# A change to a kernel

A Trainium2 kernel in raw Bass. Each change is traced through the code before it is run; then its result is given, and at the end why.

## The inputs

From the reference program:

~~~python
kernel_name = 'mk_macaron_d1_jaxref_r4_1d1b89'
~~~

The reference program's inputs, by name, type and shape:

~~~text
L0_attn_x: float32 [4, 1024, 256]
L0_attn_Wq: float32 [256, 256]
L0_attn_Wk: float32 [256, 256]
L0_attn_Wv: float32 [256, 256]
L0_attn_Wa: float32 [256, 512]
L0_attn_Wg: float32 [256, 256]
L0_attn_Wo: float32 [256, 256]
L0_attn_ln1_scale: float32 [256]
L0_attn_ln1_bias: float32 [256]
L0_attn_W1: float32 [256, 1024]
L0_attn_b1: float32 [1024]
L0_attn_W2: float32 [1024, 256]
L0_attn_b2: float32 [256]
L0_attn_ln2_scale: float32 [256]
L0_attn_ln2_bias: float32 [256]
L0_ffn_gate_w: float32 [256, 8]
L0_ffn_gate_b: float32 [8]
L0_ffn_w1: float32 [8, 256, 1024]
L0_ffn_b1: float32 [8, 1024]
L0_ffn_w2: float32 [8, 1024, 256]
L0_ffn_b2: float32 [8, 256]
~~~

## The kernel

This version passes the check below. Parts that the changes do not touch are left out, as marked.

~~~python
from contextlib import ExitStack
import concourse.bass as bass
from concourse import mybir
F32 = mybir.dt.float32
F32R = mybir.dt.float32r
BF16 = mybir.dt.bfloat16
I32 = mybir.dt.int32
ALU = mybir.AluOpType
ACT = mybir.ActivationFunctionType
AX = mybir.AxisListType.X
P = 128
BATCH, SEQ, D, F = 4, 1024, 256, 1024
N = BATCH * SEQ
NE, CAP = 8, 160
SLOTS = NE * CAP
KD, KF = D // P, F // P
NT = N // P
BT = 512
JT = BT // P
NB = N // BT
XB = 2
RB = 4
ST = SLOTS // P
BATCHES = (range(0, 2), range(2, 5), range(5, ST))
GE = 4
NG = NE // GE
GT = GE * CAP // P
GS = GE * CAP
QT = 2
QW = QT * P
RE, IM, KK, VV, GG, QQ = range(6)
NPR = 6
WE = KD * F + KF * D
# ... lines 34 to 38 left out
BIG = 8192.0
STEPS = (
# ... lines 41 to 47 stand in the diff
    (-2, "next_turn", 1), (-1, "up", 3), (1, "project", 1), (-1, "mix_norm", 1), (-1, "gelu", 3),
    (0, "tangent", 1), (-1, "split", 2), (-2, "logits", 1), (-1, "split", 3), (0, "phase", 0), (0, "gate", 0),
    (-1, "mix_turn", 1), (0, "rounding", 0), (-1, "down", 0), (1, "read", 1), (1, "project", 2),
    (0, "turns", 0), (1, "fold", 1), (-1, "out_stats", 0), (0, "turned_back", 0), (-1, "mix_split", 1),
# ... lines 52 to 58 stand in the diff
    (-2, "gelu", 7), (-1, "wo", 0), (-1, "load_quarter", 0), (-2, "split", 7), (-1, "mix_stats", 0),
    (-2, "down", 1), (-2, "out_stats", 1), (-1, "mix_norm", 0), (-1, "mix_turn", 0), (-1, "load_quarter", 1),
    (-1, "mix_split", 0), (-1, "up", 0), (-1, "gelu", 0), (-2, "out_norm", 1), (-1, "wo", 1), (-1, "up", 1),
    (-1, "gelu", 1), (-1, "split", 0), (-1, "mix_stats", 1), (-1, "up", 2), (-1, "up", 3), (-1, "split", 1),
    (-1, "gelu", 2), (-1, "split", 2), (-1, "mix_norm", 1), (-1, "gelu", 3), (-2, "next_norm", 1),
    (-1, "mix_turn", 1), (-1, "down", 0), (-1, "split", 3), (-1, "mix_split", 1), (-2, "next_turn", 1),
# ... lines 65 to 70 left out
class Chain:
    def __init__(self, eng, sem):
        self.eng, self.sem, self.base, self.n = eng, sem, 0, 0
# ... lines 74 to 77 left out
    def after(self, n=None):
        n = self.n if n is None else n
        self.eng.wait_ge(self.sem, self.base + n)
    def link(self, ins):
        self.step(ins)
        self.after()
# ... lines 84 to 87 left out
        self.par = c % 2
        self.turn = i + c // 2
# ... lines 90 to 103 left out
def norm_rows(nc, out, x, mean, rstd):
    return nc.vector.tensor_scalar(out, x, mean, rstd, ALU.subtract, ALU.mult)
def macaron_kernel(nc, x, wq, wk, wv, wa, wg, wo, ln1_s, ln1_b, w1, b1, w2, b2, ln2_s, ln2_b,
                   gate_w, gate_b, ew1, eb1, ew2, eb2, out):
    x_mid = nc.dram_tensor("x_mid", [N, D], F32, kind="Internal").ap()
    z_mid = nc.dram_tensor("z_mid", [N, D], F32, kind="Internal").ap()
    xf = x.rearrange("b s d -> (b s) d")
    outf = out.rearrange("b s d -> (b s) d")
    ctx = ExitStack()
    with ctx:
        def sb(name, shape, dt, c=ctx):
            return c.enter_context(nc.sbuf_tensor(name, shape, dt))
        cst = dict(
            ident=sb("ident", [P, P], F32), ident_r=sb("ident_r", [P, P], F32R),
            iota_p=sb("iota_p", [P, P], F32),
            before=sb("before", [P, P], F32),
# ... lines 120 to 126 left out
            gate_w=sb("gate_w_sb", [P, KD, NE], F32), gate_b=sb("gate_b_sb", [P, NE], F32),
            eb=sb("eb", [NE * KF, P], F32), eb2r=sb("eb2r", [NE * KD, P], F32),
            b1t=sb("b1t", [P, NE * KF], F32), b2t=sb("b2t", [P, NE * KD], F32),
# ... lines 130 to 135 stand in the diff
        w1_h, w1_l = sb("w1_h", [P, KD, F], F32R), sb("w1_l", [P, KD, F], F32R)
        w2_h, w2_l = sb("w2_h", [P, KF, D], F32R), sb("w2_l", [P, KF, D], F32R)
        ring0 = sb("ring0", [P, WE], F32)
        dense = dict(w_in_h=w_in_h, w_in_l=w_in_l, wo_h=wo_h, wo_l=wo_l, w1_h=w1_h, w1_l=w1_l,
# ... lines 140 to 151 stand in the diff
        sems = ctx.enter_context(Semaphores(nc))
        def sb(name, shape, dt):
            return ctx.enter_context(nc.sbuf_tensor(f"{name}_{turn}", shape, dt))
        def sem(name):
            return sems.new(f"{name}_{turn}")
        ring = [ring0] + [sb(f"ring{s}", [P, WE], F32) for s in range(1, GE)]
        xg = sb("xg", [P, ST, D], F32)
# ... lines 159 to 162 left out
        xo = sb("xo", [P, GT, D], F32)
        hot = sb("hot", [P, NT, P], BF16)
# ... lines 165 to 169 left out
        run = sb("run", [P, NE, NT], F32)
# ... lines 171 to 175 left out
        gate = sb("gate", [P, ST], F32)
        ids = [sb(f"ids{k}", [P, ST], F32) for k in range(3)]
        idx_g, idx_s = sb("idx_g", [P, ST], I32), sb("idx_s", [P, ST], I32)
        st = sb("st", [P, ST, 6], F32)
        mv = sb("mv", [P, ST, 2], F32)
        spare = sb("spare_v", [P, 1], F32)
# ... lines 182 to 193 stand in the diff
        raw_done = sem("raw_done")
        dve = sem("dve")
        gps = sem("gps")
        var_ready, rstd_ready, xn_ready = sem("var_ready"), sem("rstd_ready"), sem("xn_ready")
# ... lines 198 to 202 left out
        xg_in = [sem(f"xg_in{a}") for a in range(ST)]
# ... lines 204 to 208 left out
        otp_ready, xo_ready = sem("otp_ready"), sem("xo_ready")
        scattered = [sem(f"scattered{k}") for k in range(GT)]
# ... lines 211 to 256 left out
        def raw_view(n):
            shape = pieces[n][1].shape
            return xc[n % RB][:].rearrange("p a b -> p (a b)")[:, 0:shape[1] * shape[2]].rearrange(
                "p (k n) -> p k n", k=shape[1])
        @block.sync
        def _(sp):
            if first:
                sp.dma_start(cst["gate_w"][:], gate_w.rearrange("(k p) e -> p k e", p=P)).then_inc(gp_in, 16)
# ... lines 265 to 273 stand in the diff
                s = e % GE
                if e >= GE:
                    sp.wait_ge(down_ready, KD * (e - GE + 1))
                sp.dma_start(w1_of(s), ew1[e].rearrange("(k p) f -> p k f", p=P)).then_inc(w_in[s], 16)
# ... lines 278 to 289 stand in the diff
            if first:
                def put(t, pattern, base=0, rows=0):
                    own.step(nc.gpsimd.iota(t, pattern=pattern, base=base, channel_multiplier=rows,
                                            allow_small_or_imprecise_dtypes=True))
                own.step(nc.gpsimd.memset(cst["ident"][:], 0.0))
# ... lines 295 to 305 left out
                put(cst["tok_p"][:], [[0, 1]], rows=1)
                own.after()
                own.step(nc.gpsimd.affine_select(out=cst["ident"][:], in_=cst["ident"][:], compare_op=ALU.not_equal,
                                                 fill=1.0, base=0, pattern=[[-1, P]], channel_multiplier=1))
                own.step(nc.gpsimd.affine_select(out=cst["before"][:], in_=cst["before"][:], compare_op=ALU.is_gt,
                                                 fill=0.0, base=0, pattern=[[1, P]], channel_multiplier=-1))
# ... lines 312 to 324 stand in the diff
                        out=xg[:, a, :], out_offset=None, in_=src,
                        in_offset=bass.IndirectOffsetOnAxis(ap=idx_g[:, a:a + 1], axis=0)).then_inc(xg_in[a], 16)
            def gathered_rstd(n):
                c = slice(BATCHES[n][0], BATCHES[n][-1] + 1)
                pool.wait_ge(gvar_ready, n + 1)
                own.link(nc.gpsimd.tensor_tensor(rs[:, c], mv[:, c, 1], cst["eps_in"][:, c], ALU.add))
                nc.gpsimd.tensor_tensor(rs[:, c], rs[:, c], cst["minus_half"][:, c], ALU.pow).then_inc(grstd_ready, 1)
# ... lines 332 to 347 stand in the diff
            V = nc.vector
            if first:
                v.wait_ge(made, 1)
                own.link(V.tensor_copy(cst["ident_r"][:], cst["ident"][:]))
                v.wait_ge(bt_ready, 1)
                own.step(V.tensor_copy(cst["b1t"][:], bank[4][:, 0:NE * KF]))
                V.tensor_copy(cst["b2t"][:], bank[4][:, NE * KF:NE * (KF + KD)]).then_inc(bt_done, 1)
                def row_stats(n):
                    js = range(n % 2 * JT, (n % 2 + 1) * JT)
                    v.wait_ge(x_in[n % RB], 16 * (n // RB) + 16)
                    if n >= 2:
                        v.wait_ge(xn_ready, n - 1)
# ... lines 360 to 362 left out
                    for j in js:
                        ins = V.bn_aggr(mv[:, j, :], st[:, j, :])
                        if j < js[-1]:
                            own.step(ins)
                    ins.then_inc(var_ready, 1)
# ... lines 368 to 373 stand in the diff
                    ins.then_inc(xn_ready, 1)
                def row_logits(n):
                    v.wait_ge(lg_ready, n + 1)
                    lg = bank[2 + n % 2][:, 0:JT * NE].rearrange("p (j e) -> p j e", e=NE)
                    gb = cst["gate_b"][:].unsqueeze(1).to_broadcast([P, JT, NE])
                    V.tensor_tensor(cst["logits"][:, n * JT:(n + 1) * JT, :], lg, gb, ALU.add).then_inc(lg_done, 1)
# ... lines 380 to 386 left out
                v.wait_ge(lg_done, NB)
# ... lines 388 to 433 left out
            V.tensor_tensor(hot[:], cst["iota_p"][:].unsqueeze(1).to_broadcast([P, NT, P]),
                            row_f[:].unsqueeze(2).to_broadcast([P, NT, P]), ALU.is_equal).then_inc(hot_ready, 1)
# ... lines 436 to 446 left out
            for n, tiles in enumerate(BATCHES):
# ... lines 448 to 458 left out
                for a in tiles:
                    if a >= XB:
                        v.wait_ge(gtp_ready, a - XB + 1)
                    norm_rows(nc, xn[:, a % XB, :], xg[:, a, :], mv[:, a, 0:1],
                              rs[:, a:a + 1]).then_inc(gxn_ready, 1)
            for n, (_, hi, lo) in enumerate(pieces):
                v.wait_ge(raw_in[n % RB], 16 * (n // RB + 1))
                V.tensor_copy(hi, raw_view(n)).then_inc(raw_hi, 1)
# ... lines 467 to 482 stand in the diff
            act.wait_ge(shifted, 1)
            S.activation(r8[2], r8[0], ACT.Exp).then_inc(exped, 1)
            def turn_in(a):
                act.wait_ge(gtp_ready, a + 1)
                S.activation(xdt[:, :, a * P:(a + 1) * P],
                             bank[6 + a % 2][:, 0:KD * P].rearrange("p (k n) -> p k n", k=KD),
                             ACT.Copy).then_inc(xdt_ready, 1)
            def up(e):
# ... lines 491 to 507 left out
        def _(pe):
            T = nc.tensor
            ident = cst["ident"]
            if first:
                pe.wait_ge(made, 1)
                pe.wait_ge(gp_in, 64)
                T.transpose(bank[4][:, 0:NE * KF], cst["eb"][:], ident[0:NE * KF, 0:NE * KF])
                T.transpose(bank[4][:, NE * KF:NE * (KF + KD)], cst["eb2r"][:],
                            ident[0:NE * KD, 0:NE * KD]).then_inc(bt_ready, 1)
                pe.wait_ge(bt_done, 1)
                def row_turn(n):
                    pe.wait_ge(xn_ready, n + 1)
# ... lines 520 to 543 left out
            T.matmul(bank[3][:, NT * NE:2 * NT * NE], cst["ones"][:], m2, start=True, stop=True).then_inc(count_ready, 1)
# ... lines 545 to 557 left out
            def up(e):
# ... lines 559 to 571 left out
            def down(e):
# ... lines 573 to 576 left out
                for d in range(KD):
                    for m in range(KF):
                        ins = T.matmul(bank[4 + d][:, 0:CAP], w2_of(e % GE)[:, m, d * P:(d + 1) * P],
                                       hid[:, e % 2, m, :], start=m == 0, stop=m == KF - 1)
                    ins.then_inc(down_ready, 1)
# ... lines 582 to 588 stand in the diff
                for d in range(KD):
                    ins = T.transpose(bank[6 + a % 2][:, d * P:(d + 1) * P], eot[:, d, c], ident[:])
                ins.then_inc(otp_ready, 1)
            do = dict(turn_in=turn_in, up=up, down=down, turn_out=turn_out)
            for name, n in expert_steps():
                do[name](n)
def attention(nc, x_mid, z_mid, outf, bank, cst, dense, ring0, ew1, ew2, b1, b2, ln1_s, ln1_b, ln2_s, ln2_b):
    with ExitStack() as ctx:
        sems = ctx.enter_context(Semaphores(nc))
        def sb(name, shape, dt=F32):
            return ctx.enter_context(nc.sbuf_tensor(name, shape, dt))
        def sem(name):
            return sems.new(name)
# ... lines 602 to 608 stand in the diff
        qg = [sb(f"qg{k}", [P, KD, BT]) for k in range(2)]
# ... lines 610 to 616 stand in the diff
        yt_h = [sb(f"yt_h{k}", [P, KD, QW], F32R) for k in range(2)]
# ... lines 618 to 620 left out
        xo = sb("xq", [P, QT, D])
# ... lines 622 to 634 stand in the diff
        proj = bank[0:2]
        upb = bank[2:4]
# ... lines 637 to 648 stand in the diff
        squares, m2_ready, rho, signed = sem("squares"), sem("m2_ready"), sem("rho"), sem("signed")
        den_done, t_done = sem("den_done"), sem("t_done")
        turns, phi, rounded, frac, trig = sem("turns"), sem("phi"), sem("rounded"), sem("frac"), sem("trig")
        half_ready, ygf, ygh, yg_done = sem("half_ready"), sem("ygf"), sem("ygh"), sem("yg_done")
        wo_ready, o_attn_read = sem("wo_ready"), sem("o_attn_read")
        var = [sem(f"var{k}") for k in range(3)]
        rstd = [sem(f"rstd{k}") for k in range(3)]
        n_ready, nt_ready, yf_ready, yt_ready = sem("n_ready"), sem("nt_ready"), sem("yf_ready"), sem("yt_ready")
# ... lines 657 to 663 stand in the diff
                eng.wait_ge(s, value)
        def is_first(b):
            return isinstance(b.i, int) and b.c == 0
# ... lines 667 to 670 left out
        def run(eng, do, own, per):
            def go(b, n):
                for name, at, j in steps(b, n):
                    if name in do:
                        do[name](at, j)
            for n in range(-2, NB):
                go(Block(0, n), n)
            for k, name, j in LAST_STEPS:
                if name in do:
                    do[name](Block(0, NB + k), j)
        block = ctx.enter_context(nc.Block())
# ... lines 682 to 692 stand in the diff
                    sp.dma_start(ln1b_t[:], ln1_b.rearrange("(k p) -> p k", p=P),
                                 allow_slow_non_contiguous=True).then_inc(par_in, 16)
# ... lines 695 to 710 stand in the diff
                         ew1[0].rearrange("(k p) f -> p k f", p=P)).then_inc(ring_in, 16)
            sp.dma_start(ring0[:, KD * F:WE].rearrange("p (m d) -> p m d", m=KF),
                         ew2[0].rearrange("(m p) d -> p m d", p=P)).then_inc(ring_in, 16)
            sp.wait_ge(ring_in, 32)
        @block.gpsimd
        def _(pool):
            G = nc.gpsimd
            own = Chain(pool, gps)
            own.step(G.memset(tiny[:], TINY))
            own.step(G.memset(quarter[:], HALF_PI))
            own.step(G.memset(minus_one[:], -1.0))
            own.step(G.memset(spare[:], 0.5))
# ... lines 723 to 729 stand in the diff
                    own.step(G.tensor_tensor(shift[:], mv[:, :, 0], minus_one[:, 0:n], ALU.mult))
                own.after()
                ins = G.tensor_tensor(rs[:], rs[:], cst["minus_half"][:, 0:n], ALU.pow)
                if shift is not None:
                    own.link(ins)
                    ins = G.tensor_tensor(shift[:], shift[:], rs[:], ALU.mult)
                ins.then_inc(done, 1)
            def square(b, j):
# ... lines 738 to 759 stand in the diff
            def out_norm(b, q):
                rows = outf[bass.ds(b.n * BT + q * QW, QW), :].rearrange("(j p) d -> p j d", p=P)
                pool.wait_ge(x_ready, 2 * b.n + (q + 1))
# ... lines 763 to 773 stand in the diff
            own = Chain(v, dve)
            v.wait_ge(par_ready, 1)
            def stats(src, st, mv, n, done):
                for t in range(n):
                    own.step(V.bn_stats(st[:, t, :], src(t)))
                own.after()
                V.memset(spare_v[:], 0.0)
                for t in range(n):
                    ins = V.bn_aggr(mv[:, t, :], st[:, t, :])
# ... lines 783 to 795 stand in the diff
                                             ALU.subtract))
                for k in range(KD):
                    v.wait_ge(zh_ready, b.n * KD + (k + 1))
                    V.tensor_tensor(zt_l[:, k, :], proj[k][:], zt_h[:, k, :].bitcast(F32),
                                    ALU.subtract).then_inc(proj_read[k], 1)
            def fold(b, j):
# ... lines 802 to 805 left out
                if i == 1:
                    v.wait_ge(proj_read[0], use + (at + 2))
                    v.wait_ge(proj_ready[1], use + (at + 2))
                    V.tensor_tensor(k, k, proj[1][:], ALU.mult).then_inc(proj_read[1], 1)
                if i == 2:
                    v.wait_ge(g_tanh, b.n * 2 + (h + 1))
                    V.scalar_tensor_tensor(g, g, 1.0, proj[0][:], ALU.add, ALU.mult).then_inc(proj_read[0], 1)
                    v.wait_ge(proj_read[0], use + (at + 3))
                    v.wait_ge(proj_ready[1], use + (at + 3))
                    V.tensor_tensor(g, g, proj[1][:], ALU.mult).then_inc(proj_read[1], 1)
            def sign(b, j):
# ... lines 817 to 819 left out
            def denominator(b, j):
                own.after()
                for h in range(KD):
                    v.wait_ge(rho, b.n * 2 + (h + 1))
                    V.tensor_tensor(tg[:, h, :], tg[:, h, :], ta[:, h, :], ALU.mult).then_inc(signed, 1)
                for h in range(KD):
                    v.wait_ge(signed, b.n * 2 + (h + 1))
                    V.scalar_tensor_tensor(tc[:, h, :], tg[:, h, :], 2.0, re[:, h, :], ALU.mult,
                                           ALU.add).then_inc(den_done, 1)
            def tangent(b, h):
                v.wait_ge(den_done, b.n * 2 + (h + 1))
                own.link(V.reciprocal(tc[:, h, :], tc[:, h, :]))
                V.tensor_tensor(ta[:, h, :], im[:, h, :], tc[:, h, :], ALU.mult).then_inc(t_done, 1)
            def phase(b, j):
                for h in range(KD):
                    first = 0.0 if b.par == 0 else carry[:, h, 0:1]
                    v.wait_ge(turns, b.n * 2 + (h + 1))
                    V.tensor_tensor_scan(td[:, h, :], ta[:, h, :], ta[:, h, :], first, ALU.add,
                                         ALU.add).then_inc(phi, 1)
            def whole(b, j):
# ... lines 840 to 844 left out
            def gate(b, j):
# ... lines 846 to 860 left out
            def scan(b, part):
                k = kv[b.par]
                out, src = (k, ta) if part == 0 else (ta, tb)
                own.after()
                for h in hs:
                    first = 0.0 if b.par == 0 else carry[:, h, 1 + part:2 + part]
# ... lines 867 to 878 left out
            def gated(b, part):
                k, g = kv[b.par], qg[b.par]
                if part == 0:
# ... lines 882 to 884 left out
                    for h in hs:
                        own.after(own.n - 1 + h)
                        V.scalar_tensor_tensor(ta[:, h, :], k[:, h, :], 0.5, g[:, h, :], ALU.mult,
                                               ALU.mult).then_inc(ygf, 1)
# ... lines 889 to 892 left out
                                        ALU.subtract).then_inc(yg_done, 1)
# ... lines 894 to 902 stand in the diff
                stats(lambda t: vn[:, t, :], stq[0], mvq[0], QT, var[0])
            def mix_split(b, q):
                quarter_no = b.n * 2 + q
                v.wait_ge(yf_ready, quarter_no + 1)
                wait(v, down_ready, quarter_no)
# ... lines 908 to 914 left out
            def out_stats(b, q):
                quarter_no = b.n * 2 + q
                o = o_ffn[:].rearrange("p (t d) -> p t d", t=QT)
                v.wait_ge(down_ready, quarter_no + 1)
                stats(lambda t: o[:, t, :], stq[1], mvq[1], QT, var[1])
                v.wait_ge(var[1], quarter_no + 1)
                wait(v, o_stored, quarter_no * 16)
                wait(v, x3_ready, quarter_no)
                for t in range(QT):
                    ins = V.scalar_tensor_tensor(xo[:, t, :], o[:, t, :], mvq[1][:, t, 0:1], ln2s_b[:],
                                                 ALU.subtract, ALU.mult)
                    if t < QT - 1:
                        own.step(ins)
                ins.then_inc(o_ffn_read, 1)
            def out_norm(b, q):
# ... lines 930 to 936 stand in the diff
                    if t < QT - 1:
                        own.step(ins)
                ins.then_inc(x_ready, 1)
                v.wait_ge(x_ready, quarter_no + 1)
                wait(v, rstd[2], quarter_no)
                stats(lambda t: xo[:, t, :], stq[2], mvq[2], QT, var[2])
            def logits(b, q):
                v.wait_ge(lgq_ready, b.n * 2 + (q + 1))
                V.tensor_tensor(cst["logits"][:, bass.ds(b.n * JT + q * QT, QT), :],
                                turn_x[:, 0:QT * NE].rearrange("p (t e) -> p t e", e=NE),
# ... lines 947 to 953 stand in the diff
                own, 2 * (per_block + 2 * per_quarter) + 3)
        @block.scalar
        def _(act):
            S = nc.scalar
            own = Chain(act, actc)
            act.wait_ge(par_ready, 1)
            def norm_rows_act(out, x, rs, shift, n, done):
                for t in range(n):
                    ins = S.activation(out[:, t, :], x[:, t, :], ACT.Identity, scale=rs[:, t:t + 1],
                                       bias=shift[:, t:t + 1])
# ... lines 964 to 972 stand in the diff
            def next_norm(b, q):
                act.wait_ge(rstd[2], b.n * 2 + (q + 1))
                wait(act, x3t_ready, b.n * 2 + q)
                norm_rows_act(x3, xo, rsq[2], shq[1], QT, x3_ready)
            def z_turn(b, j):
                for k in range(KD):
                    act.wait_ge(proj_ready[k], b.n * 7 + 1)
                    S.activation(zt_h[:, k, :], proj[k][:], ACT.Copy).then_inc(zh_ready, 1)
            def read(b, j):
# ... lines 982 to 986 left out
                if i == 0:
                    if later:
                        wait(act, den_done, b.n * 2 + (h - 1))
                    S.activation(re[:, h, :], proj[0][:], ACT.Copy).then_inc(proj_read[0], 1)
                    act.wait_ge(proj_ready[1], at)
                    if later:
                        wait(act, t_done, b.n * 2 + (h - 1))
                    S.activation(im[:, h, :], proj[1][:], ACT.Copy).then_inc(proj_read[1], 1)
                if i == 1:
                    if b.c > 1 or not isinstance(b.i, int):
                        wait(act, yg_done, b.n * 2 + (h - 3))
                    S.activation(k, proj[0][:], ACT.Copy).then_inc(proj_read[0], 1)
                if i == 2:
                    S.activation(g, proj[0][:], ACT.Tanh, scale=0.5).then_inc(g_tanh, 1)
            def square(b, j):
                act.wait_ge(proj_read[0], b.n * 7 + 5)
                act.wait_ge(proj_read[1], b.n * 7 + 5)
                for h in range(KD):
                    if b.c > 0 or not isinstance(b.i, int):
                        wait(act, yg_done, b.n * 2 + (h - 1))
                    own.step(S.activation(ta[:, h, :], re[:, h, :], ACT.Square))
                    S.activation(tb[:, h, :], im[:, h, :], ACT.Square).then_inc(squares, 1)
            def root(b, j):
# ... lines 1010 to 1013 left out
            def phase(b, j):
# ... lines 1015 to 1018 left out
                for h in range(KD):
                    own.after(own.n - 1 + h)
                    S.activation(ta[:, h, :], ta[:, h, :], ACT.Copy, scale=0.15915494309189535).then_inc(turns, 1)
            def rounding(b, j):
# ... lines 1023 to 1025 left out
            def whole(b, j):
# ... lines 1027 to 1040 left out
            def gated(b, part):
                if part == 1:
                    return
                for h in range(KD):
                    act.wait_ge(ygf, b.n * 2 + (h + 1))
                    wait(act, wo_ready, b.n * 2)
                    S.activation(yg_h[:, h, :], ta[:, h, :], ACT.Copy).then_inc(ygh, 1)
# ... lines 1048 to 1054 stand in the diff
                for out in (yf, yt_h[q]):
                    for k in range(KD):
# ... lines 1057 to 1061 left out
            def gelu(b, j):
                q, m = divmod(j, KF // 2)
                act.wait_ge(up_ready[m % 2], b.n * 4 + (2 * q + m // 2 + 1))
                wait(act, h_split, b.n * 8 + (4 * q + (m - 1 if m > 1 else 0)))
# ... lines 1066 to 1071 left out
            def next_turn(b, q):
                quarter_no = b.n * 2 + q
# ... lines 1074 to 1080 stand in the diff
        def _(pe):
            T = nc.tensor
            pe.wait_ge(par_ready, 1)
            def split_matmul(out, left, right, start, stop):
                T.matmul(out, left[0], right[0], start=start, stop=False)
# ... lines 1086 to 1096 stand in the diff
                if i == 0:
                    pe.wait_ge(proj_read[1], b.n * 7 + (1 + 3 * h))
                for n in range(2):
                    wait(pe, proj_read[n], b.n * 7 + (1 + 3 * h + i))
                    c = slice((2 * i + n) * D + h * P, (2 * i + n) * D + (h + 1) * P)
# ... lines 1102 to 1105 left out
            def wo(b, q):
                quarter_no = b.n * 2 + q
                pe.wait_ge(yg_done, b.n * 2 + 2)
                wait(pe, o_attn_read, quarter_no)
# ... lines 1110 to 1115 left out
            def mix_turn(b, q):
                quarter_no = b.n * 2 + q
                pe.wait_ge(n_ready, quarter_no + 1)
                wait(pe, yf_ready, quarter_no)
# ... lines 1120 to 1124 left out
            def up(b, j):
# ... lines 1126 to 1128 left out
                wait(pe, gelu_done[m % 2], b.n * 4 + (2 * q + m // 2))
# ... lines 1130 to 1135 left out
            def down(b, q):
                quarter_no = b.n * 2 + q
                wait(pe, o_ffn_read, quarter_no)
# ... lines 1139 to 1145 left out
[:, m, c], ht_l[:, m, c]), (w2_h[:, m, :], w2_l[:, m, :]), m == 0, False)
# ... lines 1147 to 1152 left out
            def next_turn(b, q):
                quarter_no = b.n * 2 + q
                pe.wait_ge(x3_ready, quarter_no + 1)
                wait(pe, lgq_done, quarter_no)
# ... lines 1157 to 1188 left out
~~~

## The check

Each version is built for the chip and then run in the instruction-level simulator with its race detector on. The run must end, and the outputs must be finite and agree with the reference within bounds. A version can fail by a data race, a semaphore race, a deadlock, NaN or inf, wrong values, a read of memory that it has not written, or a refusal by the build. The simulator fills memory that was never written with NaN and refuses most reads of bytes that still belong to an earlier tile.

## Change 1, to the kernel above

~~~diff
--- before.py
+++ after.py
@@ -41,7 +41,7 @@
     (2, "load_z", 0), (-1, "wo", 0), (0, "read", 4), (-2, "down", 1), (-2, "gelu", 7), (-1, "load_quarter", 0),
     (-1, "load_quarter", 1), (-2, "split", 7), (0, "square", 0), (-1, "mix_stats", 0), (0, "root", 0),
     (0, "fold", 4), (-1, "mix_norm", 0), (0, "denominator", 0), (-2, "out_stats", 1), (-1, "mix_turn", 0),
-    (0, "project", 5), (-1, "mix_split", 0), (-1, "up", 0), (0, "read", 5), (1, "z_norm", 0), (0, "fold", 5),
+    (0, "project", 5), (-1, "mix_split", 0), (-1, "up", 0), (0, "read", 5), (0, "fold", 5),
     (1, "z_turn", 0), (-2, "out_norm", 1), (-1, "gelu", 0), (-1, "up", 1), (1, "z_low", 0), (0, "tangent", 0),
     (-1, "wo", 1), (1, "project", 0), (0, "gate_half", 0), (-1, "split", 0), (-1, "up", 2), (-1, "gelu", 1),
     (-2, "next_norm", 1), (-1, "mix_stats", 1), (-1, "split", 1), (1, "read", 0), (-1, "gelu", 2),
@@ -52,7 +52,7 @@
     (-1, "up", 4), (-1, "up", 5), (0, "scan", 0), (1, "project", 3), (-1, "out_norm", 0), (1, "read", 2),
     (1, "fold", 2), (0, "scan", 1), (-1, "gelu", 4), (-1, "gelu", 5), (-1, "split", 4), (-1, "up", 6),
     (-1, "next_norm", 0), (0, "rotate", 0), (-1, "next_turn", 0), (-1, "split", 5), (1, "read", 3),
-    (-1, "up", 7), (1, "project", 4), (-1, "gelu", 6), (0, "gated", 0), (2, "z_stats", 0), (0, "gated", 1),
+    (-1, "up", 7), (1, "project", 4), (-1, "gelu", 6), (0, "gated", 0), (0, "gated", 1),
     (-1, "logits", 0), (-1, "split", 6),
 )
 LAST_STEPS = (
@@ -130,6 +130,7 @@
             eps_in=sb("eps_in", [P, ST], F32), eps_ln=sb("eps_ln", [P, ST], F32),
             minus_half=sb("minus_half", [P, ST], F32),
             logits=sb("logits", [P, NT, NE], F32),
+            ln2b=sb("ln2b", [P, D], F32),
         )
         w_in_h, w_in_l = sb("w_in_h", [P, KD, NPR * D], F32R), sb("w_in_l", [P, KD, NPR * D], F32R)
         wo_h, wo_l = sb("wo_h", [P, KD, D], F32R), sb("wo_l", [P, KD, D], F32R)
@@ -140,12 +141,12 @@
                      w2_h=w2_h, w2_l=w2_l)
         dense_src = (wa, wk, wv, wg, wq, wo, w1, w2)
         bank = [ctx.enter_context(nc.psum_tensor(f"bank{k}", [P, 512], F32)) for k in range(8)]
-        expert_half_step(nc, 0, xf, x_mid, xf, bank, cst, ring0, gate_w, gate_b, ew1, eb1, ew2, eb2, dense,
+        expert_half_step(nc, 0, xf, x_mid, z_mid, ln2_b, bank, cst, ring0, gate_w, gate_b, ew1, eb1, ew2, eb2, dense,
                          dense_src)
         attention(nc, x_mid, z_mid, outf, bank, cst, dense, ring0, ew1, ew2, b1, b2, ln1_s, ln1_b, ln2_s, ln2_b)
-        expert_half_step(nc, 1, outf, outf, None, bank, cst, ring0, gate_w, gate_b, ew1, eb1, ew2, eb2, None,
+        expert_half_step(nc, 1, outf, outf, None, None, bank, cst, ring0, gate_w, gate_b, ew1, eb1, ew2, eb2, None,
                          None)
-def expert_half_step(nc, turn, src, dst, copy_from, bank, cst, ring0, gate_w, gate_b, ew1, eb1, ew2, eb2,
+def expert_half_step(nc, turn, src, dst, z_rows, shift_row, bank, cst, ring0, gate_w, gate_b, ew1, eb1, ew2, eb2,
                      dense, dense_src):
     first = turn == 0
     with ExitStack() as ctx:
@@ -182,12 +183,19 @@
         rs = sb("rs", [P, ST], F32)
         if first:
             xc = [sb(f"xc{k}", [P, JT, D], F32) for k in range(RB)]
+            xs = [xg[:, k * JT:(k + 1) * JT, :] for k in range(2)]
+            xso = hot[:].rearrange("p t n -> p (t n)").bitcast(F32)[:, 0:GT * D].rearrange("p (t d) -> p t d", d=D)
+            sto, mvo = sb("sto", [P, ST, 6], F32), sb("mvo", [P, ST, 2], F32)
+            rso = sb("rso", [P, ST], F32)
             xt = [hid[:, k].rearrange("p m n -> p (m n)")[:, 0:KD * BT].rearrange("p (k n) -> p k n", k=KD)
                   for k in range(2)]
         made = sem("made")
         gp_in = sem("gp_in")
         x_in = [sem(f"x_in{k}") for k in range(RB)]
-        copied = sem("copied")
+        z_kept, xs_kept = [sem(f"z_kept{k}") for k in range(RB)], [sem(f"xs_kept{k}") for k in range(2)]
+        xo_made, row_in = sem("xo_made"), sem("row_in")
+        xs_ready, ovar, orstd, xso_ready = sem("xs_ready"), sem("ovar"), sem("orstd"), sem("xso_ready")
+        z_scattered = [sem(f"z_scattered{k}") for k in range(GT)]
         w_in = [sem(f"w_in{k}") for k in range(GE)]
         raw_in = [sem(f"raw_in{k}") for k in range(RB)]
         raw_hi = sem("raw_hi")
@@ -265,9 +273,11 @@
                 sp.dma_start(cst["gate_b"][:], gate_b.partition_broadcast(P)).then_inc(gp_in, 16)
                 sp.dma_start(cst["eb"][:], eb1.rearrange("e (m p) -> (e m) p", p=P)).then_inc(gp_in, 16)
                 sp.dma_start(cst["eb2r"][:], eb2.rearrange("e (m p) -> (e m) p", p=P)).then_inc(gp_in, 16)
+                sp.dma_start(cst["ln2b"][:], shift_row.partition_broadcast(P)).then_inc(row_in, 16)
                 for n in range(NB):
                     if n >= RB:
                         sp.wait_ge(tp_ready, KD * (n - RB + 1))
+                        sp.wait_ge(z_kept[n % RB], 16 * (n // RB))
                     sp.dma_start(xc[n % RB][:], src[n * BT:(n + 1) * BT, :].rearrange("(j p) d -> p j d", p=P)).then_inc(
                         x_in[n % RB], 16)
             for e in range(0 if first else 1, NE):
@@ -278,12 +288,12 @@
                 sp.dma_start(w2_of(s), ew2[e].rearrange("(m p) d -> p m d", p=P)).then_inc(w_in[s], 16)
                 if first and e == GE - 1:
                     sp.wait_ge(tp_ready, NB * KD)
+                    for k in range(RB):
+                        sp.wait_ge(z_kept[k], 16 * (NB // RB))
                     for n, (piece, _, _) in enumerate(pieces):
                         if n >= RB:
                             sp.wait_ge(raw_done, n + 1 - RB)
                         sp.dma_start(raw_view(n), piece).then_inc(raw_in[n % RB], 16)
-                        if n == RB - 1:
-                            sp.dma_start(dst, copy_from).then_inc(copied, 16)
         @block.gpsimd
         def _(pool):
             own = Chain(pool, gps)
@@ -312,13 +322,23 @@
                 own.step(nc.gpsimd.memset(cst["not_first"][:, :, 0:1], 0.0))
                 own.after()
                 nc.gpsimd.memset(rs[:], 0.0).then_inc(made, 1)
+                pool.wait_ge(row_in, 16)
                 for n in range(NB):
                     js = slice(n % 2 * JT, (n % 2 + 1) * JT)
+                    pool.wait_ge(x_in[n % RB], 16 * (n // RB) + 16)
+                    if n >= 2:
+                        pool.wait_ge(xs_kept[n % 2], 16 * (n // 2))
+                    nc.gpsimd.tensor_tensor(xs[n % 2], xc[n % RB][:],
+                                            cst["ln2b"][:].unsqueeze(1).to_broadcast([P, JT, D]),
+                                            ALU.add).then_inc(xs_ready, 1)
                     pool.wait_ge(var_ready, n + 1)
                     own.link(nc.gpsimd.tensor_tensor(rs[:, js], mv[:, js, 1], cst["eps_in"][:, js], ALU.add))
                     nc.gpsimd.tensor_tensor(rs[:, js], rs[:, js], cst["minus_half"][:, js],
                                             ALU.pow).then_inc(rstd_ready, 1)
             pool.wait_ge(idx_ready, 1)
+            if first:
+                for k in range(2):
+                    pool.wait_ge(xs_kept[k], 16 * (NB // 2))
             def gather(tiles):
                 for a in tiles:
                     nc.gpsimd.indirect_dma_start(
@@ -332,16 +352,31 @@
             for n, tiles in enumerate((range(0, 5), range(5, 8), range(8, ST))):
                 gather(tiles)
                 gathered_rstd(n)
+            def scatter(a, to, rows, done):
+                nc.gpsimd.indirect_dma_start(
+                    out=to, out_offset=bass.IndirectOffsetOnAxis(ap=idx_s[:, a:a + 1], axis=0),
+                    in_=rows[:, a % GT, :], in_offset=None, bounds_check=N - 1,
+                    oob_is_err=False).then_inc(done[a % GT], 16)
             if first:
-                pool.wait_ge(copied, 16)
+                for k in range(RB):
+                    pool.wait_ge(z_kept[k], 16 * (NB // RB))
             for a in range(ST):
-                pool.wait_ge(xo_ready, a + 1)
-                nc.gpsimd.indirect_dma_start(
-                    out=dst, out_offset=bass.IndirectOffsetOnAxis(ap=idx_s[:, a:a + 1], axis=0),
-                    in_=xo[:, a % GT, :], in_offset=None, bounds_check=N - 1,
-                    oob_is_err=False).then_inc(scattered[a % GT], 16)
+                if first:
+                    pool.wait_ge(ovar, a + 1)
+                    own.link(nc.gpsimd.tensor_tensor(rso[:, a:a + 1], mvo[:, a, 1:2], cst["eps_in"][:, 0:1], ALU.add))
+                    nc.gpsimd.tensor_tensor(rso[:, a:a + 1], rso[:, a:a + 1], cst["minus_half"][:, 0:1],
+                                            ALU.pow).then_inc(orstd, 1)
+                    pool.wait_ge(xso_ready, a + 1)
+                    scatter(a, dst, xso, scattered)
+                    pool.wait_ge(xo_ready, a + 1)
+                    scatter(a, z_rows, xo, z_scattered)
+                else:
+                    pool.wait_ge(xo_ready, a + 1)
+                    scatter(a, dst, xo, scattered)
             for k in range(GT):
                 pool.wait_ge(scattered[k], 16 * NG)
+                if first:
+                    pool.wait_ge(z_scattered[k], 16 * NG)
         @block.vector
         def _(v):
             own = Chain(v, dve)
@@ -368,6 +403,7 @@
                 def row_norm(n):
                     v.wait_ge(rstd_ready, n + 1)
                     v.wait_ge(var_ready, n + 1)
+                    v.wait_ge(xs_ready, n + 1)
                     for t in range(JT):
                         j = n % 2 * JT + t
                         ins = norm_rows(nc, xc[n % RB][:, t, :], xc[n % RB][:, t, :], mv[:, j, 0:1], rs[:, j:j + 1])
@@ -467,16 +503,36 @@
                 v.wait_ge(raw_hi, n + 1)
                 V.tensor_tensor(lo, raw_view(n), hi.bitcast(F32), ALU.subtract).then_inc(raw_done, 1)
             for a in range(ST):
+                k = a % GT
                 v.wait_ge(otp_ready, a + 1)
                 if a >= GT:
-                    v.wait_ge(scattered[a % GT], 16)
-                V.scalar_tensor_tensor(xo[:, a % GT, :], bank[6 + a % 2][:, 0:D], gate[:, a:a + 1], xg[:, a, :],
-                                       ALU.mult, ALU.add).then_inc(xo_ready, 1)
+                    v.wait_ge((z_scattered if first else scattered)[k], 16)
+                if not first:
+                    V.scalar_tensor_tensor(xo[:, k, :], bank[6 + a % 2][:, 0:D], gate[:, a:a + 1], xg[:, a, :],
+                                           ALU.mult, ALU.add).then_inc(xo_ready, 1)
+                    continue
+                V.scalar_tensor_tensor(xo[:, k, :], bank[6 + a % 2][:, 0:D], gate[:, a:a + 1], xg[:, a, :],
+                                       ALU.mult, ALU.add).then_inc(xo_made, 1)
+                v.wait_ge(xo_made, a + 1)
+                own.link(V.bn_stats(sto[:, a, :], xo[:, k, :]))
+                V.bn_aggr(mvo[:, a, :], sto[:, a, :]).then_inc(ovar, 1)
+                if a >= GT:
+                    v.wait_ge(scattered[k], 16)
+                V.tensor_tensor(xso[:, k, :], xo[:, k, :], cst["ln2b"][:], ALU.add).then_inc(xso_ready, 1)
+                v.wait_ge(ovar, a + 1)
+                v.wait_ge(orstd, a + 1)
+                norm_rows(nc, xo[:, k, :], xo[:, k, :], mvo[:, a, 0:1], rso[:, a:a + 1]).then_inc(xo_ready, 1)
         @block.scalar
         def _(act):
             S = nc.scalar
             if first:
                 for n in range(NB):
+                    rows = slice(n * BT, (n + 1) * BT)
+                    act.wait_ge(xs_ready, n + 1)
+                    act.dma_start(dst[rows, :].rearrange("(j p) d -> p j d", p=P), xs[n % 2]).then_inc(xs_kept[n % 2], 16)
+                    act.wait_ge(xn_ready, n + 1)
+                    act.dma_start(z_rows[rows, :].rearrange("(j p) d -> p j d", p=P),
+                                  xc[n % RB][:]).then_inc(z_kept[n % RB], 16)
                     for d in range(KD):
                         act.wait_ge(tp_ready, KD * n + d + 1)
                         S.activation(xt[n % 2][:, d, :], bank[4 * (n % 2) + d][:], ACT.Copy).then_inc(xt_ready, 1)
@@ -582,7 +638,7 @@
             def turn_out(a):
                 pe.wait_ge(eo_done, KD * (-(-(a + 1) * P // CAP)))
                 if a > 1:
-                    pe.wait_ge(xo_ready, a - 1)
+                    pe.wait_ge(xo_made if first else xo_ready, a - 1)
                 else:
                     pe.wait_ge(xdt_ready, ST)
                 c = slice(a % GT * P, (a % GT + 1) * P)
@@ -602,7 +658,7 @@
         w_in_h, w_in_l, wo_h, wo_l = (dense[k] for k in ("w_in_h", "w_in_l", "wo_h", "wo_l"))
         w1_h, w1_l, w2_h, w2_l = (dense[k] for k in ("w1_h", "w1_l", "w2_h", "w2_l"))
         ident, ident_r = cst["ident"], cst["ident_r"]
-        zb = [sb(f"zb{k}", [P, JT, D]) for k in range(2)]
+        zb = [sb(f"zb{k}", [P, JT, D]) for k in range(3)]
         zt_h, zt_l = sb("zt_h", [P, KD, BT], F32R), sb("zt_l", [P, KD, BT], F32R)
         re, im = sb("re", [P, KD, BT]), sb("im", [P, KD, BT])
         kv = [sb(f"kv{k}", [P, KD, BT]) for k in range(2)]
@@ -610,7 +666,6 @@
         ta, tb, tg, tc, td = (sb(f"t_{k}", [P, KD, BT]) for k in "abgcd")
         carry = sb("carry", [P, KD, 3])
         yg_h, yg_l = sb("yg_h", [P, KD, BT], F32R), sb("yg_l", [P, KD, BT], F32R)
-        zr = [sb(f"zr{k}", [P, QT, D]) for k in range(2)]
         xr = [sb(f"xr{k}", [P, QT, D]) for k in range(2)]
         vn = sb("vn", [P, QT, D])
         yf = sb("yf", [P, KD, QW])
@@ -622,13 +677,12 @@
         x3 = sb("x3", [P, QT, D])
         x3t = sb("x3t", [P, KD, QW])
         ln1s_t, ln1b_t, b1_t = sb("ln1s_t", [P, KD]), sb("ln1b_t", [P, KD]), sb("b1_tt", [P, KF])
-        ln2s_b, ln2b_b = sb("ln2s_b", [P, D]), sb("ln2b_b", [P, D])
+        ln2s_b = sb("ln2s_b", [P, D])
         b2_raw, b2_hl = sb("b2_raw", [64, D]), sb("b2_hl", [64, D], F32R)
         b2_up, ones_r = sb("b2_up", [64, D], F32R), sb("ones_r", [64, P], F32R)
         tiny, quarter, minus_one = sb("tiny", [P, 1]), sb("quarter", [P, 1]), sb("minus_one", [P, JT])
         spare, spare_v = sb("spare", [P, 1]), sb("spare_w", [P, 1])
-        stz, stq = sb("stz", [P, JT, 6]), [sb(f"stq{k}", [P, QT, 6]) for k in range(3)]
-        mvz, rsz, shz = sb("mvz", [P, JT, 2]), sb("rsz", [P, JT]), sb("shz", [P, JT])
+        stq = [sb(f"stq{k}", [P, QT, 6]) for k in range(3)]
         shq = [sb(f"shq{k}", [P, QT]) for k in range(2)]
         mvq = [sb(f"mvq{k}", [P, QT, 2]) for k in range(3)]
         rsq = [sb(f"rsq{k}", [P, QT]) for k in range(3)]
@@ -637,12 +691,10 @@
         turn_n, turn_x, o_attn, o_ffn = bank[4:8]
         par_in, par_ready, ring_in = sem("par_in"), sem("par_ready"), sem("ring_in")
         dve, actc, gps = sem("dve_own"), sem("act_own"), sem("gps_own")
-        z_in = [sem(f"z_in{k}") for k in range(2)]
-        z_stored = [sem(f"z_stored{k}") for k in range(2)]
-        zr_in = [sem(f"zr_in{k}") for k in range(2)]
+        z_in = [sem(f"z_in{k}") for k in range(3)]
         xr_in = [sem(f"xr_in{k}") for k in range(2)]
         o_stored = sem("o_stored")
-        zvar, zrstd, z_ready, zh_ready = sem("zvar"), sem("zrstd"), sem("z_ready"), sem("zh_ready")
+        zh_ready = sem("zh_ready")
         proj_ready = [sem(f"proj_ready{k}") for k in range(2)]
         proj_read = [sem(f"proj_read{k}") for k in range(2)]
         g_tanh = sem("g_tanh")
@@ -657,7 +709,7 @@
         up_ready = [sem(f"upq_ready{k}") for k in range(2)]
         gelu_done = [sem(f"geluq_done{k}") for k in range(2)]
         h_split, down_ready, o_ffn_read = sem("h_split"), sem("downq_ready"), sem("o_ffn_read")
-        xb_ready, x_ready, x3_ready = sem("xb_ready"), sem("x_ready"), sem("x3_ready")
+        x_ready, x3_ready = sem("x_ready"), sem("x3_ready")
         x3t_ready, x3t_done, lgq_ready, lgq_done = sem("x3t_ready"), sem("x3t_done"), sem("lgq_ready"), sem("lgq_done")
         def wait(eng, s, value):
             if not isinstance(value, int) or value > 0:
@@ -682,11 +734,10 @@
         @block.sync
         def _(sp):
             def load_z(b, j):
-                rows = x_mid[bass.ds(b.n * BT, BT), :].rearrange("(j p) d -> p j d", p=P)
-                if b.c > 1 or not isinstance(b.i, int):
-                    sp.wait_ge(zh_ready, (b.n - 1) * KD)
-                    sp.wait_ge(z_stored[b.par], b.turn * 16)
-                sp.dma_start(zb[b.par][:], rows).then_inc(z_in[b.par], 16)
+                rows = z_mid[b.n * BT:(b.n + 1) * BT, :].rearrange("(j p) d -> p j d", p=P)
+                if b.n >= 3:
+                    sp.wait_ge(o_attn_read, 2 * (b.n - 2))
+                sp.dma_start(zb[b.n % 3][:], rows).then_inc(z_in[b.n % 3], 16)
                 if is_first(b):
                     sp.dma_start(ln1s_t[:], ln1_s.rearrange("(k p) -> p k", p=P),
                                  allow_slow_non_contiguous=True).then_inc(par_in, 16)
@@ -695,16 +746,12 @@
                     sp.dma_start(b1_t[:], b1.rearrange("(k p) -> p k", p=P),
                                  allow_slow_non_contiguous=True).then_inc(par_in, 16)
                     sp.dma_start(ln2s_b[:], ln2_s.partition_broadcast(P)).then_inc(par_in, 16)
-                    sp.dma_start(ln2b_b[:], ln2_b.partition_broadcast(P)).then_inc(par_in, 16)
                     sp.dma_start(b2_raw[0:1, :], b2.partition_broadcast(1)).then_inc(par_in, 16)
                     sp.dma_start(b2_raw[32:33, :], b2.partition_broadcast(1)).then_inc(par_in, 16)
             def load_quarter(b, q):
                 r = bass.ds(b.n * BT + q * QW, QW)
-                zrows = z_mid[r, :].rearrange("(j p) d -> p j d", p=P)
                 xrows = x_mid[r, :].rearrange("(j p) d -> p j d", p=P)
-                wait(sp, z_stored[b.par], b.turn * 16 + 16)
                 wait(sp, x_ready, 2 * b.n - 1 + q)
-                sp.dma_start(zr[q][:], zrows).then_inc(zr_in[q], 16)
                 sp.dma_start(xr[q][:], xrows).then_inc(xr_in[q], 16)
             run(sp, dict(load_z=load_z, load_quarter=load_quarter), Chain(sp, gps), 0)
             sp.dma_start(ring0[:, 0:KD * F].rearrange("p (k f) -> p k f", k=KD),
@@ -723,7 +770,7 @@
             own.step(G.memset(b2_hl[:].bitcast(F32), 0.0))
             own.step(G.memset(ones_r[:].bitcast(F32), 1.0))
             own.after()
-            G.memset(rsz[:], 0.0).then_inc(par_ready, 1)
+            G.memset(rsq[0][:], 0.0).then_inc(par_ready, 1)
             def power(rs, mv, eps, n, done, shift=None):
                 own.step(G.tensor_tensor(rs[:], mv[:, :, 1], cst[eps][:, 0:n], ALU.add))
                 if shift is not None:
@@ -738,22 +785,9 @@
                 for h in range(KD):
                     pool.wait_ge(squares, b.n * 2 + (h + 1))
                     G.tensor_tensor(ta[:, h, :], ta[:, h, :], tb[:, h, :], ALU.add).then_inc(m2_ready, 1)
-            def z_stats(b, j):
-                pool.wait_ge(zvar, b.n + 1)
-                power(rsz, mvz, "eps_in", JT, zrstd, shz)
-            def z_norm(b, j):
-                rows = z_mid[bass.ds(b.n * BT, BT), :].rearrange("(j p) d -> p j d", p=P)
-                pool.wait_ge(z_ready, b.n + 1)
-                pool.dma_start(rows, zb[b.par][:]).then_inc(z_stored[b.par], 16)
             def mix_stats(b, q):
                 pool.wait_ge(var[0], 2 * b.n + (q + 1))
                 power(rsq[0], mvq[0], "eps_ln", QT, rstd[0], shq[0])
-            def mix_norm(b, q):
-                if is_first(b):
-                    pool.wait_ge(par_in, 16 * 7)
-                pool.wait_ge(xr_in[q], b.n * 16 + 16)
-                G.tensor_tensor(xr[q][:], xr[q][:], ln2b_b[:].unsqueeze(1).to_broadcast([P, QT, D]),
-                                ALU.add).then_inc(xb_ready, 1)
             def out_stats(b, q):
                 pool.wait_ge(var[1], 2 * b.n + (q + 1))
                 power(rsq[1], mvq[1], "eps_ln", QT, rstd[1])
@@ -763,11 +797,9 @@
                 pool.dma_start(rows, xo[:]).then_inc(o_stored, 16)
                 pool.wait_ge(var[2], 2 * b.n + (q + 1))
                 power(rsq[2], mvq[2], "eps_in", QT, rstd[2], shq[1])
-            run(pool, dict(square=square, z_stats=z_stats, z_norm=z_norm, mix_stats=mix_stats, mix_norm=mix_norm,
+            run(pool, dict(square=square, mix_stats=mix_stats,
                            out_stats=out_stats, out_norm=out_norm), own, 2 * (3 + 2 * (3 + 1 + 3)))
             pool.wait_ge(o_stored, 16 * 2 * NB)
-            for k in range(2):
-                pool.wait_ge(z_stored[k], 16 * NB // 2)
         @block.vector
         def _(v):
             V = nc.vector
@@ -783,13 +815,9 @@
                     if t < n - 1:
                         own.step(ins)
                 ins.then_inc(done, 1)
-            def z_stats(b, j):
-                v.wait_ge(z_in[b.par], b.turn * 16 + 16)
-                wait(v, zrstd, b.n)
-                stats(lambda t: zb[b.par][:, t, :], stz, mvz, JT, zvar)
             def z_low(b, j):
                 if is_first(b):
-                    v.wait_ge(par_in, 16 * 7)
+                    v.wait_ge(par_in, 16 * 6)
                     own.step(V.tensor_copy(b2_hl[0:1, :], b2_raw[0:1, :]))
                     own.link(V.tensor_copy(b2_up[32:33, :], b2_raw[32:33, :]))
                     own.link(V.tensor_tensor(b2_hl[32:33, :], b2_raw[32:33, :], b2_up[32:33, :].bitcast(F32),
@@ -894,9 +922,9 @@
             def mix_stats(b, q):
                 quarter_no = b.n * 2 + q
                 v.wait_ge(wo_ready, quarter_no + 1)
-                v.wait_ge(zr_in[q], b.n * 16 + 16)
+                v.wait_ge(z_in[b.n % 3], b.n // 3 * 16 + 16)
                 wait(v, nt_ready, quarter_no)
-                V.tensor_tensor(vn[:], o_attn[:].rearrange("p (t d) -> p t d", t=QT), zr[q][:],
+                V.tensor_tensor(vn[:], o_attn[:].rearrange("p (t d) -> p t d", t=QT), zb[b.n % 3][:, q * QT:(q + 1) * QT, :],
                                 ALU.add).then_inc(o_attn_read, 1)
                 v.wait_ge(o_attn_read, quarter_no + 1)
                 wait(v, rstd[0], quarter_no)
@@ -930,7 +958,7 @@
                 quarter_no = b.n * 2 + q
                 v.wait_ge(o_ffn_read, quarter_no + 1)
                 v.wait_ge(rstd[1], quarter_no + 1)
-                v.wait_ge(xb_ready, quarter_no + 1)
+                v.wait_ge(xr_in[q], b.n * 16 + 16)
                 for t in range(QT):
                     ins = V.scalar_tensor_tensor(xo[:, t, :], xo[:, t, :], rsq[1][:, t:t + 1], xr[q][:, t, :],
                                                  ALU.mult, ALU.add)
@@ -947,7 +975,7 @@
                                 cst["gate_b"][:].unsqueeze(1).to_broadcast([P, QT, NE]), ALU.add).then_inc(lgq_done, 1)
             per_block = (2 * JT - 1) + 10 * KD
             per_quarter = (2 * QT - 1) + (3 * QT - 2) + (3 * QT - 2)
-            run(v, dict(z_stats=z_stats, z_low=z_low, fold=fold, square=sign,
+            run(v, dict(z_low=z_low, fold=fold, square=sign,
                         denominator=denominator, tangent=tangent, phase=phase, turns=whole, gate=gate,
                         turned_back=turned_back, scan=scan, rotate=rotate, gated=gated, mix_stats=mix_stats, mix_split=mix_split,
                         split=split, out_stats=out_stats, out_norm=out_norm, logits=logits),
@@ -964,9 +992,6 @@
                     if t < n - 1:
                         own.step(ins)
                 ins.then_inc(done, 1)
-            def z_norm(b, j):
-                act.wait_ge(zrstd, b.n + 1)
-                norm_rows_act(zb[b.par], zb[b.par], rsz, shz, JT, z_ready)
             def mix_norm(b, q):
                 act.wait_ge(rstd[0], b.n * 2 + (q + 1))
                 norm_rows_act(vn, vn, rsq[0], shq[0], QT, n_ready)
@@ -1048,7 +1073,7 @@
             def mix_turn(b, q):
                 quarter_no = b.n * 2 + q
                 if is_first(b):
-                    act.wait_ge(par_in, 16 * 7)
+                    act.wait_ge(par_in, 16 * 6)
                 act.wait_ge(nt_ready, quarter_no + 1)
                 wait(act, yt_ready, quarter_no)
                 wait(act, down_ready, quarter_no - 1)
@@ -1074,7 +1099,7 @@
                 act.wait_ge(x3t_ready, quarter_no + 1)
                 wait(act, lgq_ready, quarter_no)
                 S.activation(x3t[:].rearrange("p k n -> p (k n)"), turn_x[:], ACT.Copy).then_inc(x3t_done, 1)
-            run(act, dict(z_norm=z_norm, mix_norm=mix_norm, next_norm=next_norm, z_turn=z_turn, read=read, square=square, root=root, phase=phase, rounding=rounding, turns=whole,
+            run(act, dict(mix_norm=mix_norm, next_norm=next_norm, z_turn=z_turn, read=read, square=square, root=root, phase=phase, rounding=rounding, turns=whole,
                           gate_half=gate_half, gated=gated, mix_turn=mix_turn, gelu=gelu, next_turn=next_turn), own,
                 2 * (13 + (JT - 1) + 2 * (3 + KF + 2 * (QT - 1))))
         @block.tensor
@@ -1086,11 +1111,11 @@
                 T.matmul(out, left[0], right[1], start=False, stop=False)
                 return T.matmul(out, left[1], right[0], start=False, stop=stop)
             def z_turn(b, j):
-                pe.wait_ge(z_ready, b.n + 1)
+                pe.wait_ge(z_in[b.n % 3], b.n // 3 * 16 + 16)
                 for k in range(KD):
                     wait(pe, proj_read[k], b.n * 7)
                     for t in range(JT):
-                        ins = T.transpose(proj[k][:, t * P:(t + 1) * P], zb[b.par][:, t, k * P:(k + 1) * P], ident[:])
+                        ins = T.transpose(proj[k][:, t * P:(t + 1) * P], zb[b.n % 3][:, t, k * P:(k + 1) * P], ident[:])
                     ins.then_inc(proj_ready[k], 1)
             def project(b, j):
                 h, i = divmod(j, 3)
~~~

### Trace

1. The diff, in order.
   - STEPS loses `(1, "z_norm", 0)` and `(2, "z_stats", 0)`.
   - `cst` gains `ln2b` [P, 256].
   - The half-step takes `z_rows` and `shift_row`. It gains aliases `xs` (over `xg`) and `xso` (over `hot`), tiles `sto`, `mvo`, `rso`, and semaphores `z_kept`, `xs_kept`, `xo_made`, `row_in`, `xs_ready`, `ovar`, `orstd`, `xso_ready`, `z_scattered`.
   - SP loads `ln2b`, waits on `z_kept`, and drops the bulk copy.
   - Pool adds `ln2b` into `xs`, guards the gathers, computes `rso`, and scatters twice.
   - Vector adds output statistics, `xso` and an in-place norm. ACT stores `xs` and `xc`. PE `turn_out` waits on `xo_made`.
   - Attention: `zb` goes to three buffers. `zr`, `ln2b_b`, the z statistics, `z_stored` and `xb_ready` go. `par_in` targets drop from 112 to 96.

2. Does `xs` hold the right bytes when stored? For n=0, Pool waits `row_in` 16 and `x_in[0]` 16, then writes `xg[:, 0:4]`. ACT waits `xs_ready` 1 and stores. At n=2 Pool waits `xs_kept[0]` at 16*(2//2)=16, and at n=7 `xs_kept[1]` at 48, which is three stores (1, 3, 5). Each next store is issued only after the following `xs_ready`, so one store per semaphore is in flight. The count is exact.

3. Can Vector normalise `xc` in place before Pool reads it? `row_norm` now has `v.wait_ge(xs_ready, n + 1)`, so Pool's read is finished. ACT's store of `xc` waits `xn_ready` n+1. SP reloads `xc[n % RB]` after `z_kept[n % RB]` reaches 16*(n//RB): n=4 needs 16, n=7 needs 16. The raw pieces reuse `xc` after all four reach 16*(8//4)=32. Pool's `x_in` wait for n precedes any reload of n+4, because that reload needs `tp_ready`, hence `xn_ready`, hence `xs_ready`. Closed.

4. Is there a cycle among SP, Pool, Vector and ACT? Pool n needs `xs_kept` of n-2, issued by ACT in iteration n-2 after `xs_ready`. ACT n waits `xn_ready` n+1, which needs Pool's `rstd_ready` n+1 and its earlier `xs_ready`. SP n needs `z_kept` of n-4. Each of these edges points to a smaller n or an earlier line of the same n. ACT's `tp_ready` wait at n needs only `row_turn(n)` after `xn_ready`. No cycle in the printed lines.

5. Gathers write `xg`, which still serves as `xs`. Before the first gather Pool waits both `xs_kept` at 16*(8//2)=64, all stores done. The base rows of `x_mid` are therefore complete before scatters as well; `z_kept` at 32 likewise precedes the scatter loop, covering `z_mid`. DRAM write-after-write is ordered by full completion counts, which the Trainium skill's DMA page states as the ordering available.

6. Is `xso` safe over `hot`? `hot` is 32*128*2 = 8192 bytes; `xso` needs 5*256*4 = 5120. PE reads `hot` while ranking tokens, before `idx_ready` and the gathers. The first `xso` write follows `otp_ready` 1 from a later PE transpose, and the tensor-engine page says matmuls complete in program order. The exact reading lines are left out; the printed order supports the alias.

7. Output loop. At a=0: xo written (`xo_made` 1), Vector waits it, `bn_stats` linked, `bn_aggr` gives `ovar` 1. Pool computes `rso` (`orstd` 1) then waits `xso_ready`. Vector writes `xso`, waits `ovar` and `orstd`, normalises `xo` in place, `xo_ready` 1; Pool scatters both. At a=5: `z_scattered[0]` 16 before rewriting `xo`, `scattered[0]` 16 before `xso`; Pool issued both at a=0. At a=9 the same with k=4. The second scatter on each semaphore comes after Vector's wait, through `xso_ready` or `xo_ready`. Final waits are 32 on each. No deadlock and no double meeting.

8. Does the in-place norm collide with the `xso` add that reads the same `xo` slot? Both are Vector instructions, the read issued first and the write later. `orstd` does not order them. The PSUM page says VectorE's queue is strict FIFO, and the vector page says the next op does not start until the pipe empties, though a next op that is not held starts earlier. What it warns of is read-after-write, and this is write-after-read. Likely closed, though no wait orders the two.

9. `turn_out(a)` rewrites `bank[6 + a % 2]` after `xo_made` a-1, the count when slot a-2's PSUM read is finished; `xo_made` is that reading instruction. In turn 1 `xo_ready` is kept. `bn_stats` and the norm use SBUF only.

10. Attention `zb`. Block m uses buffer m%3. `load_z` of block m waits `o_attn_read` at 2*(m-2): m=3 needs 2, both quarters of block 0. In step n=1 that load sits ahead of `load_quarter` for block 0 on SP. Does `mix_stats` of block 0 need those quarter rows? It reads `o_attn` and `zb`; `out_norm` of block 0, which needs `xr`, comes later in the list, and `out_norm` of block n-2 uses rows loaded one step before. The load completes before `z_turn` of block 3 in step 2. At m=7 the target is 10. No hang.

11. `z_in[b.n % 3]` is awaited at b.n//3*16+16: 16 for blocks 0 to 2, 32 for 3, 48 for 6. PE's reads of the old block finish before `wo`, hence before `o_attn_read`. The slice `zb[:, q*QT:(q+1)*QT, :]` names rows q*256 onward, the rows `zr` held. The add has one PSUM operand, which VectorE may take.

12. Values: `x_mid` now carries x plus the shift, for untouched rows through `xs` and routed rows through `xso`; its only remaining attention reader is `xr`, where the shift was added before. `z_mid` carries the plain norm with `eps_in`, as the removed step gave. `out_norm` waits `xr_in[q]` directly at 16*b.n+16. Six parameter loads remain, 96.

13. Space: attention trades 4 KiB of `zr` for 4 KiB of `zb` and moves 1 KiB; the half-step grows by about 1.4 KiB. The total cannot be formed. `ln2b` is written before its first read through `row_in`.

14. No fault stands. The riskiest new access is the reuse of `xg` as staging, closed by `pool.wait_ge(xs_kept[k], 16 * (NB // 2))`; next is the three-deep `zb`, closed by `sp.wait_ge(o_attn_read, 2 * (b.n - 2))`. The forecast is that the version passes, with left-out lines the main remaining doubt.

Verdict before the run: it passes the check (chance of passing: 82 in 100).

### Result

The version passed the check.

## Why change 1 passed

A near version failed with a semaphore race:

~~~text
SemaphoreRace: PE (I-1085) waits for semaphore $101 gp_in_0 >= 64, which can be met by SP (I-52) (incremented it to 16), SP (I-53) (incremented it to 32), SP (I-54) (incremented it to 48), SP (I-55) (incremented it to 64) and also by SP (I-53) (incremented it to 32), SP (I-54) (incremented it to 48), SP (I-55) (incremented it to 64), SP (I-56) (incremented it to 80): on hardware the wait may pass after either.
~~~

From that version to this one:

~~~diff
--- before.py
+++ after.py
@@ -194,5 +194,5 @@
         x_in = [sem(f"x_in{k}") for k in range(RB)]
         z_kept, xs_kept = [sem(f"z_kept{k}") for k in range(RB)], [sem(f"xs_kept{k}") for k in range(2)]
-        xo_made = sem("xo_made")
+        xo_made, row_in = sem("xo_made"), sem("row_in")
         xs_ready, ovar, orstd, xso_ready = sem("xs_ready"), sem("ovar"), sem("orstd"), sem("xso_ready")
         z_scattered = [sem(f"z_scattered{k}") for k in range(GT)]
@@ -274,5 +274,5 @@
                 sp.dma_start(cst["eb"][:], eb1.rearrange("e (m p) -> (e m) p", p=P)).then_inc(gp_in, 16)
                 sp.dma_start(cst["eb2r"][:], eb2.rearrange("e (m p) -> (e m) p", p=P)).then_inc(gp_in, 16)
-                sp.dma_start(cst["ln2b"][:], shift_row.partition_broadcast(P)).then_inc(gp_in, 16)
+                sp.dma_start(cst["ln2b"][:], shift_row.partition_broadcast(P)).then_inc(row_in, 16)
                 for n in range(NB):
                     if n >= RB:
@@ -323,5 +323,5 @@
                 own.after()
                 nc.gpsimd.memset(rs[:], 0.0).then_inc(made, 1)
-                pool.wait_ge(gp_in, 80)
+                pool.wait_ge(row_in, 16)
                 for n in range(NB):
                     js = slice(n % 2 * JT, (n % 2 + 1) * JT)
~~~

The place where the change could most easily have broken is the new load of `cst["ln2b"]`. It is a fifth DMA in the group `gate_w`, `gate_b`, `eb`, `eb2r`, whose four increments of 16 feed `gp_in`, and PE waits `pe.wait_ge(gp_in, 64)` before transposing `eb` and `eb2r`.

In the near version the fifth load also did `.then_inc(gp_in, 16)`. Five increments then make 80, so any four of them reach 64. The message names this: PE's wait for 64 can be met by SP I-52 to I-55, or by I-53 to I-56. PE could transpose while one of the four loads is still in flight.

The passing version sends the load to its own semaphore, `.then_inc(row_in, 16)`, and Pool waits `row_in` 16. `gp_in` again receives only 64 in the printed lines, so 64 means all four have landed.

The rule comes from the message, and the Trainium skill's DMA page agrees: transfers in flight that share a semaphore can fill each other's count, and completion is not first-in-first-out per issuing engine. The same hazard therefore holds on the chip; the chip case is not run.

`par_in` keeps the sound form: six printed loads, target `16 * 6`.

The trace in hindsight. The forecast was right, but the deciding place was barely tested: step 2 notes "Pool waits `row_in` 16" and step 13 says `ln2b` is written "through `row_in`", yet neither asks what a fifth increment on `gp_in` would do to PE's wait for 64.

Step 11's counts hold when recounted: block 6 gives 6//3*16+16 = 48, and "32 for 3" holds for blocks 3 to 5 alike.

Step 6 rested on left-out lines for PE's reads of `hot`, and step 13 on an unformed space total; the pass settles both for the simulator and build.

To carry over. When a DMA load is added beside others that share a semaphore, check every wait on that semaphore for a target below the new total, since any subset of the increments that adds up to the target may meet it, unless each increment left out is ordered after the wait or after the increments that the wait counts.
